# A change to a kernel

A Trainium2 kernel in raw Bass. Each change is traced through the code before it is run; then its result is given, and at the end why.

## The inputs

From the reference program:

~~~python
kernel_name = 'mk_vit_tower_d1_tok_img1024_r4_37e685'
~~~

The reference program's inputs, by name, type and shape:

~~~text
x: float32 [64, 3, 96, 96]
L0_tok_W: float32 [256, 768]
L0_tok_b: float32 [256]
L0_tok_cls_token: float32 [1, 1, 256]
L0_tok_pos_enc: float32 [1, 37, 256]
L0_attn_time_mix_k: float32 [256]
L0_attn_time_mix_v: float32 [256]
L0_attn_time_mix_r: float32 [256]
L0_attn_time_decay: float32 [256]
L0_attn_time_first: float32 [256]
L0_attn_Wk: float32 [256, 256]
L0_attn_Wv: float32 [256, 256]
L0_attn_Wr: float32 [256, 256]
L0_attn_Wo: float32 [256, 256]
L0_attn_ln_w: float32 [256]
L0_attn_ln_b: float32 [256]
L0_ffn_w_gate: float32 [704, 256]
L0_ffn_w_up: float32 [704, 256]
L0_ffn_w_down: float32 [256, 704]
~~~

## The kernel

This version passes the check below. Parts that the changes do not touch are left out, as marked.

~~~python
from contextlib import ExitStack
import concourse.bass as bass
from concourse import mybir
F32 = mybir.dt.float32
I32 = mybir.dt.int32
BF16 = mybir.dt.bfloat16
ALU = mybir.AluOpType
ACT = mybir.ActivationFunctionType
AX = mybir.AxisListType
P = 128
IMAGES, CH, SIDE, PATCH = 64, 3, 96, 16
NP = SIDE // PATCH
T = NP * NP + 1
C = 256
KC = C // P
FEAT = CH * PATCH * PATCH
FC = FEAT // P
INNER = 704
IC = -(-INNER // P)
# ... lines 20 to 58 stand in the diff
        def sb(name, shape, dt=F32):
            return ctx.enter_context(nc.sbuf_tensor(name, shape, dt))
        def sem(name):
            return ctx.enter_context(nc.semaphore(name))
        ident = sb("ident", [P, P])
        onehot = sb("onehot", [T, GT])
        pos = sb("pos", [T, C])
        pos_add = sb("pos_add", [T, C])
        vec = sb("vec", [P, 7, KC])
        one_minus = sb("one_minus", [P, 3, KC])
# ... lines 69 to 75 stand in the diff
        w_t = sb("w_t", [P, FC, C])
        att_t = sb("att_t", [P, 4, KC, C])
        gu_t = sb("gu_t", [P, KC, 2 * INNER])
        dn_t = sb("dn_t", [P, IC, C])
# ... lines 80 to 86 stand in the diff
        mixed = sb("mixed", [P, 3, KC, GT])
        r_sb = sb("r_sb", [P, KC, GT])
        s_sb = sb("s_sb", [P, HALF])
        sk_sb = sb("sk_sb", [P, HALF])
        skv_sb = sb("skv_sb", [P, HALF])
        rkv = sb("rkv", [P, KC, GT])
        h2 = sb("h2", [P, TILES, C])
        stats3 = sb("stats3", [P, TILES, 6])
        mv3 = sb("mv3", [P, TILES, 2])
        ln3 = sb("ln3", [P, TILES, 2])
# ... lines 97 to 113 left out
        res = sb("res", [P, TILES, C])
        banks = [ctx.enter_context(nc.psum_tensor(f"bank{i}", [P, 512], F32)) for i in range(8)]
        full = [sem(f"bank_full{i}") for i in range(8)]
        free = [sem(f"bank_free{i}") for i in range(8)]
        s_const = sem("constants_made")
        s_par = sem("small_parameters_loaded")
        s_w = sem("embed_weight_loaded")
        s_att = sem("mixing_weights_loaded")
        s_gu = sem("gate_up_loaded")
        s_dn = sem("down_loaded")
        s_x = sem("images_loaded")
# ... lines 125 to 130 left out
        s_bn1 = sem("ln1_stats_ready")
        s_ln1 = sem("ln1_step")
        s_z = sem("normed_ready")
        s_hu = sem("residual_ready")
        s_xt = sem("xt_ready")
        s_mix = sem("mix_own_part_ready")
        s_mixed = sem("mixed_ready")
        s_r = sem("receptance_ready")
        s_kv = sem("kv_step")
        s_bn3 = sem("ln3_step_vector")
        s_ln3 = sem("ln3_step_pool")
        s_xq = sem("x_quant_step")
        s_xdq = sem("x_dequantised")
        s_xdqt = sem("x_on_channels")
        s_silu = sem("silu_ready")
        s_hq = sem("h_quant_step")
        s_hdq = sem("h_dequantised")
# ... lines 148 to 188 stand in the diff
            nc.gpsimd.memset(onehot[:, :], 0.0).then_inc(s_const, 1)
            pool.wait_ge(s_const, 2)
            nc.gpsimd.affine_select(out=ident[:, :], in_=ident[:, :], compare_op=ALU.not_equal, fill=1.0,
                                    base=0, pattern=[[-1, P]], channel_multiplier=1).then_inc(s_const, 1)
# ... lines 193 to 267 stand in the diff
            act.dma_start(pos[:, :], pos_enc[0, :, :]).then_inc(s_par, 16)
            act.dma_start(pos_add[0:1, :], cls_token[0, :, :]).then_inc(s_par, 16)
            act.dma_start(pos_add[1:T, :], b.rearrange("(a n) -> a n", a=1).broadcast_to([T - 1, C])).then_inc(s_par, 16)
            for m, w in enumerate((w_gate, w_up)):
                act.dma_start(gu_nat[:, m, 0:IC - 1, :],
                              w[0:(IC - 1) * P, :].rearrange("(i p) c -> p i c", p=P)).then_inc(s_gu, 16)
# ... lines 274 to 318 stand in the diff
                    bank, used = b_bank(grp, "gu", j, p)
# ... lines 320 to 326 stand in the diff
                    src = banks[bank][:, 0:3 * P].rearrange("p (k n) -> p k n", k=3)
                    if half == 0:
                        nc.scalar.activation(h_dqt[:, j % 2, 0:3, 0:n], src[:, :, 0:n], ACT.Copy).then_inc(free[bank], 1)
                    else:
                        nc.scalar.activation(h_dqt[:, j % 2, 3:5, 0:n], src[:, 0:2, 0:n], ACT.Copy).then_inc(s_hdqt, 1)
                        nc.scalar.activation(h_dqt[0:IL, j % 2, 5, 0:n], src[0:IL, 2, 0:n], ACT.Copy).then_inc(free[bank], 1)
            def ffn_weights():
                n = 0
                for m in range(2):
                    for k in range(KC):
                        for lo, hi in ((0, 384), (384, INNER)):
# ... lines 338 to 340 left out
                            for c0, cn in PIECES:
                                s, e = max(lo, c0), min(hi, c0 + cn)
                                if s < e:
                                    parts.append((2 * c0 + m * cn + s - c0, s - lo, e - s))
                            for i, (d0, s0, w) in enumerate(parts):
                                ins = nc.scalar.activation(gu_t[:, k, d0:d0 + w], banks[bank][:, s0:s0 + w], ACT.Copy)
                                ins.then_inc(free[bank] if i == len(parts) - 1 else s_wt, 1)
                            n += 1
                for c0, c1 in ((0, 2), (2, 4), (4, 5), (5, 6)):
                    bank, used = b_pre(n)
                    act.wait_ge(full[bank], used + 1)
                    rows = IL if c1 == IC else P
# ... lines 353 to 385 stand in the diff
            nc.vector.tensor_tensor(pos[:, :], pos[:, :], pos_add[:, :], ALU.add).then_inc(s_pos, 1)
            nc.vector.memset(decay_t[:, :, :], 0.0).then_inc(s_prep, 1)
            dve.wait_ge(s_vec, 16)
            nc.vector.tensor_scalar(one_minus[:, :, :], vec[:, 0:3, :], -1.0, 1.0, ALU.mult, ALU.add).then_inc(s_prep, 1)
            dve.wait_ge(s_act, 1)
            dve.wait_ge(s_prep, 1)
            for k in range(KC):
                dt = decay_t[:, k, :].rearrange("p (i t) -> p i t", t=T)[:, :, 1:T]
                nc.vector.tensor_scalar(dt, dt, decay_sg[:, k:k + 1], None, ALU.add).then_inc(s_prep, 1)
# ... lines 395 to 422 left out
            def weight_quant(i):
                m = i // 2
                if i < 4:
                    dve.wait_ge(s_gu, 64)
                    n, nb = (P, (IC - 1) * XB) if i % 2 == 0 else (IL, XB)
                    src = (gu_nat[:, m, 0:IC - 1, :].rearrange("p i c -> p (i c)") if i % 2 == 0
                           else gu_nat[0:IL, m, IC - 1, :])
                else:
                    dve.wait_ge(s_dn, 16)
                    n, nb = P, KC * HB
                    src = dn_nat[:, :, :].rearrange("p d n -> p (d n)")
                w = nb * BLK
                base = i * WQ_STEPS
                if i:
                    dve.wait_ge(s_wq, base)
                grid(src, n, nb, w_sc[0:n, 0:nb], s_wq, base)
                grid_end(n, nb, w_q[0:n, 0:w], s_wq, base)
                dve.wait_ge(s_wq, base + 8)
                nc.vector.tensor_tensor(blocks(src), blocks(w_q[0:n, 0:w]),
# ... lines 442 to 486 stand in the diff
                nc.vector.tensor_tensor(h2[0:n, j, :], banks[bank][0:n, 0:C], hu[0:n, j, :], ALU.add).then_inc(free[bank], 1)
                dve.wait_ge(free[bank], used + 1)
                nc.vector.bn_stats(stats3[0:n, j, :], h2[0:n, j, :]).then_inc(s_bn3, 1)
# ... lines 490 to 497 stand in the diff
                                        ALU.subtract, ALU.mult).then_inc(s_xq, 1)
                dve.wait_ge(s_xq, base + 1)
                grid(u2[0:n, :], n, XB, x_sc[0:n, j, :], s_xq, base + 1)
# ... lines 501 to 507 stand in the diff
                    nc.vector.tensor_tensor(hid[0:n, c0:c0 + cn], banks[bank][0:n, cn:2 * cn],
# ... lines 509 to 555 stand in the diff
                bank, used = job
                if not (isinstance(used, int) and used == 0):
# ... lines 558 to 568 stand in the diff
                nc.tensor.matmul(ps[0:n, 0:C], onehot[:, j * P:j * P + n], pos[:, :], start=True, stop=False)
                for c in range(FC):
                    last = nc.tensor.matmul(ps[0:n, 0:C], patch_t[:, c, j * P:j * P + n], w_t[:, c, :],
# ... lines 572 to 595 stand in the diff
                    last = nc.tensor.matmul(ps[0:n, 0:C], rkv[:, k, j * P:j * P + n], att_t[:, 3, k, :],
# ... lines 597 to 610 stand in the diff
                    ps, done = take(b_bank(grp, "gu", j, p))
                    for k in range(KC):
                        last = nc.tensor.matmul(ps[0:n, 0:2 * cn], x_dqt[:, j, k, 0:n], gu_t[:, k, 2 * c0:2 * (c0 + cn)],
# ... lines 614 to 620 stand in the diff
                    for k in range(3):
                        c = 3 * half + k
                        rows = IL if c == IC - 1 else P
                        last = nc.tensor.transpose(ps[0:rows, k * P:k * P + n], h_dq[0:n, j % 2, c * P:c * P + rows],
# ... lines 625 to 631 stand in the diff
                ps, done = take(b_bank(grp, "dn", j))
                for c in range(IC):
                    rows = IL if c == IC - 1 else P
                    last = nc.tensor.matmul(ps[0:n, 0:C], h_dqt[0:rows, j % 2, c, 0:n], dn_t[0:rows, c, :],
                                            start=(c == 0), stop=(c == IC - 1))
                last.then_inc(done, 1)
            def ffn_weights():
                n = 0
                for m in range(2):
                    pe.wait_ge(s_wq, (2 * m + 2) * WQ_STEPS)
                    for k in range(KC):
                        for i0, i1 in ((0, 3), (3, IC)):
# ... lines 644 to 649 left out
                            last.then_inc(done, 1)
                            n += 1
                pe.wait_ge(s_wq, 5 * WQ_STEPS)
                for c0, c1 in ((0, 2), (2, 4), (4, 5), (5, 6)):
                    ps, done = take(b_pre(n))
                    for c in range(c0, c1):
                        rows = IL if c == IC - 1 else P
                        for d in range(KC):
                            last = nc.tensor.transpose(ps[0:rows, (c - c0) * C + d * P:(c - c0) * C + (d + 1) * P],
# ... lines 659 to 710 stand in the diff
        "b": inputs["L0_tok_b"], "cls_token": inputs["L0_tok_cls_token"], "pos_enc": inputs["L0_tok_pos_enc"],
        "w_gate": inputs["L0_ffn_w_gate"], "w_up": inputs["L0_ffn_w_up"], "w_down": inputs["L0_ffn_w_down"],
    }
def kernel(**inputs):
# ... lines 715 to 728 left out
~~~

## The check

Each version is built for the chip and then run in the instruction-level simulator with its race detector on. The run must end, and the outputs must be finite and agree with the reference within bounds. A version can fail by a data race, a semaphore race, a deadlock, NaN or inf, wrong values, a read of memory that it has not written, or a refusal by the build. The simulator fills memory that was never written with NaN and refuses most reads of bytes that still belong to an earlier tile.

## Change 1, to the kernel above

~~~diff
--- before.py
+++ after.py
@@ -20,39 +20,51 @@
 IL = INNER - (IC - 1) * P
 BLK = 16
 XB, HB = C // BLK, INNER // BLK
-GI = 16
-GROUPS = IMAGES // GI
+GI = 17
+GROUPS = -(-IMAGES // GI)
+LAST = GROUPS - 1
+GI_LAST = IMAGES - LAST * GI
 GT = GI * T
-HALF_I = GI // 2
-HALF = HALF_I * T
+GT_LAST = GI_LAST * T
+HALF = -(-GI // 2) * T
 TILES = -(-GT // P)
-TN = [min(P, GT - P * j) for j in range(TILES)]
 PIECES = [(0, 256), (256, 256), (512, 192)]
 NPC = len(PIECES)
 EPS = 1e-5
 BELOW_ONE = 1.0 - 2.0 ** -22
 MAGIC = float(2 ** 22)
 B_BANKS, A_BANKS = 5, 3
-A_JOBS = TILES + TILES + 3 * 2 * KC + TILES
-B_JOBS = TILES * (1 + NPC + 2 + 1)
 GU_JOBS = 2 * KC * 2
 DN_JOBS = 4
 B_PRE = GU_JOBS + DN_JOBS
+QUADS = [(0, 0), (1, 0), (0, 1), (1, 1)]
+def is_last(grp):
+    return isinstance(grp, int) and grp == LAST
+def tokens(grp):
+    return GT_LAST if is_last(grp) else GT
+def tiles(grp):
+    return -(-tokens(grp) // P)
+def tile(grp, j):
+    return min(P, tokens(grp) - P * j)
+def halves(grp):
+    images = tokens(grp) // T
+    cut = -(-images // 2) * T
+    return (0, cut), (cut, tokens(grp))
+def a_order(n):
+    order = [("em", i) for i in range(min(n, 4))] + [("zt", i) for i in range(3)]
+    order += ([("em", 4)] if n > 4 else []) + [("zt", i) for i in range(3, n)]
+    order += [(kind, q) for q in range(4) for kind in "rkv"]
+    return order + [("wo", i) for i in range(n)]
+def b_order(n):
+    order = [("xt", 0)]
+    for j in range(n + 1):
+        order += [("gu", j, p) for p in range(NPC)] if j < n else []
+        order += [("ht", j - 1, 0), ("ht", j - 1, 1), ("dn", j - 1)] if j >= 1 else []
+        order += [("xt", j + 1)] if j + 1 < n else []
+    return order
+A_JOBS, B_JOBS = len(a_order(TILES)), len(b_order(TILES))
 assert A_JOBS % A_BANKS == 0 and B_JOBS % B_BANKS == 0
-QUADS = [(0, 0), (1, 0), (0, 1), (1, 1)]
-def a_job(kind, i):
-    first = {"em": 0, "zt": TILES, "r": 2 * TILES, "kv": 2 * TILES + 4, "wo": 2 * TILES + 12}
-    return first[kind] + i
-def b_order():
-    order = []
-    for j in range(TILES + 1):
-        if j < TILES:
-            order += [("xt", j)] + [("gu", j, p) for p in range(NPC)]
-        if j >= 1:
-            order += [("ht", j - 1, 0), ("ht", j - 1, 1), ("dn", j - 1)]
-    return order
-B_ORDER = b_order()
-def build(nc, patches, w_embed, vectors, w_mix, b, cls_token, pos_enc, w_gate, w_up, w_down, out):
+def build(nc, patches, patches_last, w_embed, vectors, w_mix, b, cls_token, pos_enc, w_gate, w_up, w_down, out):
     out_v = out.rearrange("i t c -> (i t) c")
     ctx = ExitStack()
     with ctx:
@@ -69,7 +81,7 @@
         decay_sg = sb("decay_sg", [P, KC])
         first_e = sb("first_e", [P, KC])
         decay_t = sb("decay_t", [P, KC, HALF])
-        cst = sb("cst", [P, 4])
+        cst = sb("cst", [P, 8])
         mark = sb("mark", [P, 1])
         gu_nat = sb("gu_nat", [P, 2, IC, C])
         dn_nat = sb("dn_nat", [P, KC, INNER])
@@ -80,7 +92,8 @@
         patch_t = sb("patch_t", [P, FC, GT])
         stats1 = sb("stats1", [P, TILES, 6])
         mv1 = sb("mv1", [P, TILES, 2])
-        ln1 = sb("ln1", [P, TILES, 11])
+        var1 = sb("var1", [P, TILES, 2])
+        ln1 = sb("ln1", [P, TILES, 6])
         z = sb("z", [P, TILES, C])
         hu = sb("hu", [P, TILES, C])
         xt = sb("xt", [P, KC, GT])
@@ -148,41 +161,51 @@
         s_hdqt = sem("h_on_channels")
         s_out = sem("result_stored")
         def a_bank(grp, kind, i):
-            n = a_job(kind, i)
+            n = a_order(tiles(grp)).index((kind, i))
             return B_BANKS + n % A_BANKS, grp * (A_JOBS // A_BANKS) + n // A_BANKS
         def b_bank(grp, *job):
-            n = B_PRE + B_ORDER.index(job)
+            n = B_PRE + b_order(tiles(grp)).index(job)
             return n % B_BANKS, grp * (B_JOBS // B_BANKS) + n // B_BANKS
         def b_pre(n):
             return n % B_BANKS, n // B_BANKS
+        CREDIT = TILES
         WQ_STEPS = 9
         XQ_STEPS = 9
         HQ_STEPS = 8
         KV_STEPS = 2
-        LN1_STEPS = 11
-        LN3_STEPS = 2
+        LN1_STEPS = 4
+        LN3_STEPS = 1
         block = ctx.enter_context(nc.Block())
         @block.sync
         def _(sp):
             def load_patches(grp):
-                sp.dma_start(patch_t[:, :, :], patches[bass.ds(grp, 1), :, :, :].rearrange("o p c n -> p (o c) n")
-                             ).then_inc(s_x, 16)
-            def store(grp):
-                for j in range(TILES):
+                src = patches_last if is_last(grp) else patches[bass.ds(grp, 1), :, :, :].rearrange("o p c n -> p (o c) n")
+                sp.dma_start(patch_t[:, :, 0:tokens(grp)], src).then_inc(s_x, 16)
+            def store(grp, *js):
+                for j in js:
                     bank, used = b_bank(grp, "dn", j)
                     sp.wait_ge(free[bank], used + 1)
-                    sp.dma_start(out_v[bass.ds(grp * GT + j * P, TN[j]), :],
-                                 res[0:TN[j], j, :]).then_inc(s_out, 16)
+                    sp.dma_start(out_v[bass.ds(grp * GT + j * P, tile(grp, j)), :],
+                                 res[0:tile(grp, j), j, :]).then_inc(s_out, 16)
+            sp.sem_inc(s_out, 16 * CREDIT)
             sp.dma_start(w_t[:, :, :], w_embed).then_inc(s_w, 16)
             load_patches(0)
             sp.dma_start(att_t[:, :, :, :], w_mix).then_inc(s_att, 16)
-            with sp.Fori(0, GROUPS - 1) as g:
-                bank, used = a_bank(g, "em", TILES - 1)
+            def next_patches(grp, done):
+                bank, used = a_bank(done, "em", tiles(done) - 1)
                 sp.wait_ge(full[bank], used + 1)
-                load_patches(g + 1)
-                store(g)
-            store(GROUPS - 1)
-            sp.wait_ge(s_out, 16 * TILES * GROUPS)
+                load_patches(grp)
+            next_patches(1, 0)
+            with sp.Fori(0, LAST - 2) as g:
+                store(g, 0, 1)
+                next_patches(g + 2, g + 1)
+                store(g, *range(2, TILES))
+            store(LAST - 2, 0, 1)
+            next_patches(LAST, LAST - 1)
+            store(LAST - 2, *range(2, TILES))
+            store(LAST - 1, *range(TILES))
+            store(LAST, *range(tiles(LAST)))
+            sp.wait_ge(s_out, 16 * (CREDIT + TILES * LAST + tiles(LAST)))
         @block.gpsimd
         def _(pool):
             nc.gpsimd.memset(ident[:, :], 0.0).then_inc(s_const, 1)
@@ -193,75 +216,58 @@
             oh = onehot[:, :].rearrange("p (i t) -> p i t", t=T)
             nc.gpsimd.affine_select(out=oh, in_=oh, compare_op=ALU.not_equal, fill=1.0,
                                     base=0, pattern=[[0, GI], [-1, T]], channel_multiplier=1).then_inc(s_const, 1)
-            for i, value in enumerate((-0.5, EPS, -1.0, 1.0)):
+            for i, value in enumerate((-0.5, -0.5, -1.0, 1.0, 1.0, 1.0 + EPS, EPS, EPS * EPS)):
                 nc.gpsimd.memset(cst[:, i:i + 1], value).then_inc(s_const, 1)
-            pool.wait_ge(s_const, 8)
+            pool.wait_ge(s_const, 12)
             def small(out, in0, in1, op, step):
                 nc.gpsimd.tensor_tensor(out, in0, in1, op).then_inc(step, 1)
             def ln1_small(grp, j):
-                n = TN[j]
-                mean, var = mv1[0:n, j, 0:1], mv1[0:n, j, 1:2]
-                a, r1, w, nm, r12, nb, s1, nb1, w1, w2, r2 = [ln1[0:n, j, k:k + 1] for k in range(11)]
-                half, eps, neg, one = [cst[0:n, k:k + 1] for k in range(4)]
+                n = tile(grp, j)
                 base = (grp * TILES + j) * LN1_STEPS
-                pool.wait_ge(s_bn1, 2 * (grp * TILES + j) + 2)
-                small(a, var, eps, ALU.add, s_ln1)
-                small(nm, mean, neg, ALU.mult, s_ln1)
-                pool.wait_ge(s_ln1, base + 1)
-                small(r1, a, half, ALU.pow, s_ln1)
-                pool.wait_ge(s_ln1, base + 3)
-                small(w, var, r1, ALU.mult, s_ln1)
-                pool.wait_ge(s_ln1, base + 4)
-                small(w1, w, r1, ALU.mult, s_ln1)
-                pool.wait_ge(s_ln1, base + 5)
-                small(w2, w1, eps, ALU.add, s_ln1)
-                pool.wait_ge(s_ln1, base + 6)
-                small(r2, w2, half, ALU.pow, s_ln1)
-                pool.wait_ge(s_ln1, base + 7)
-                small(r12, r1, r2, ALU.mult, s_ln1)
-                pool.wait_ge(s_ln1, base + 8)
-                small(nb, nm, r12, ALU.mult, s_ln1)
-                small(s1, r1, one, ALU.add, s_ln1)
-                small(nb1, nm, r1, ALU.mult, s_ln1)
+                neg, one = cst[0:n, 2:3], cst[0:n, 3:4]
+                pool.wait_ge(s_bn1, 3 * (grp * TILES + j) + 3)
+                small(ln1[0:n, j, 0:2], var1[0:n, j, :], cst[0:n, 0:2], ALU.pow, s_ln1)
+                small(ln1[0:n, j, 2:3], mv1[0:n, j, 0:1], neg, ALU.mult, s_ln1)
+                pool.wait_ge(s_ln1, base + 2)
+                small(ln1[0:n, j, 3:5], ln1[0:n, j, 0:2], ln1[0:n, j, 2:3].broadcast_to([n, 2]), ALU.mult, s_ln1)
+                small(ln1[0:n, j, 5:6], ln1[0:n, j, 0:1], one, ALU.add, s_ln1)
             def ln3_small(grp, j):
-                n = TN[j]
-                base = (grp * TILES + j) * LN3_STEPS
-                pool.wait_ge(s_bn3, 2 * (grp * TILES + j) + 2)
-                small(ln3[0:n, j, 0:1], mv3[0:n, j, 1:2], cst[0:n, 1:2], ALU.add, s_ln3)
-                pool.wait_ge(s_ln3, base + 1)
+                n = tile(grp, j)
+                pool.wait_ge(s_bn3, 3 * (grp * TILES + j) + 3)
                 small(ln3[0:n, j, 1:2], ln3[0:n, j, 0:1], cst[0:n, 0:1], ALU.pow, s_ln3)
             def blocks(ap):
                 return ap.rearrange("p (k e) -> p k e", e=BLK)
             def x_dequant(grp, j):
-                n = TN[j]
+                n = tile(grp, j)
                 pool.wait_ge(s_xq, (grp * TILES + j + 1) * XQ_STEPS)
                 nc.gpsimd.tensor_tensor(blocks(x_dq[0:n, j, :]), blocks(x_q[0:n, j, :]),
                                         x_sc[0:n, j, :].unsqueeze(2).broadcast_to([n, XB, BLK]),
                                         ALU.mult).then_inc(s_xdq, 1)
             def h_dequant(grp, j):
-                n = TN[j]
+                n = tile(grp, j)
                 pool.wait_ge(s_hq, (grp * TILES + j + 1) * HQ_STEPS)
                 nc.gpsimd.tensor_tensor(blocks(h_dq[0:n, j % 2, :]), blocks(h_q[0:n, j % 2, :]),
                                         h_sc[0:n, j, :].unsqueeze(2).broadcast_to([n, HB, BLK]),
                                         ALU.mult).then_inc(s_hdq, 1)
-            def phase(a, bb):
-                if bb is not None:
-                    x_dequant(bb, 0)
-                for j in range(TILES):
+            def phase(a, b):
+                for j in range(-1, TILES):
+                    if b is not None:
+                        if j + 1 < tiles(b):
+                            x_dequant(b, j + 1)
+                        if 0 <= j < tiles(b):
+                            h_dequant(b, j)
                     if a is not None:
-                        for i in ((0, 1), (2, 3), (4,), (), ())[j]:
-                            ln1_small(a, i)
-                    if bb is not None:
-                        if j + 1 < TILES:
-                            x_dequant(bb, j + 1)
-                        h_dequant(bb, j)
+                        for i in {-1: (0, 1), 0: (2,), 1: (3,), 2: (4,)}.get(j, ()):
+                            if i < tiles(a):
+                                ln1_small(a, i)
                 if a is not None:
-                    for j in range(TILES):
+                    for j in range(tiles(a)):
                         ln3_small(a, j)
             phase(0, None)
-            with pool.Fori(0, GROUPS - 1) as g:
+            with pool.Fori(0, LAST - 1) as g:
                 phase(g + 1, g)
-            phase(None, GROUPS - 1)
+            phase(LAST, LAST - 1)
+            phase(None, LAST)
         @block.scalar
         def _(act):
             act.dma_start(vec[:, :, :], vectors).then_inc(s_vec, 16)
@@ -274,45 +280,47 @@
                 act.dma_start(gu_nat[0:IL, m, IC - 1, :], w[(IC - 1) * P:INNER, :]).then_inc(s_gu, 16)
             act.dma_start(dn_nat[:, :, :], w_down.rearrange("(d p) n -> p d n", p=P)).then_inc(s_dn, 16)
             def norm(grp, j):
-                n = TN[j]
+                n = tile(grp, j)
                 bank, used = a_bank(grp, "em", j)
                 act.wait_ge(s_ln1, (grp * TILES + j + 1) * LN1_STEPS)
                 nc.scalar.activation(z[0:n, j, :], banks[bank][0:n, 0:C], ACT.Identity,
-                                     scale=ln1[0:n, j, 4:5], bias=ln1[0:n, j, 5:6]).then_inc(s_z, 1)
+                                     scale=ln1[0:n, j, 1:2], bias=ln1[0:n, j, 4:5]).then_inc(s_z, 1)
                 nc.scalar.activation(hu[0:n, j, :], banks[bank][0:n, 0:C], ACT.Identity,
-                                     scale=ln1[0:n, j, 6:7], bias=ln1[0:n, j, 7:8]).then_inc(free[bank], 1)
+                                     scale=ln1[0:n, j, 5:6], bias=ln1[0:n, j, 3:4]).then_inc(free[bank], 1)
             def affine(grp, j):
-                n = TN[j]
+                n = tile(grp, j)
                 bank, used = a_bank(grp, "zt", j)
                 act.wait_ge(full[bank], used + 1)
                 nc.scalar.activation(xt[:, 0, j * P:j * P + n], banks[bank][:, 0:n], ACT.Identity,
                                      scale=vec[:, 3, 0:1], bias=vec[:, 4, 0:1]).then_inc(s_xt, 1)
                 nc.scalar.activation(xt[:, 1, j * P:j * P + n], banks[bank][:, P:P + n], ACT.Identity,
                                      scale=vec[:, 3, 1:2], bias=vec[:, 4, 1:2]).then_inc(free[bank], 1)
-            def own_parts(grp):
-                bank, used = a_bank(grp, "zt", TILES - 1)
+            def own_parts(grp, hf):
+                lo, hi = halves(grp)[hf]
+                bank, used = a_bank(grp, "zt", min(-(-hi // P), tiles(grp)) - 1)
                 act.wait_ge(free[bank], used + 1)
-                for m in range(3):
+                for m in (2, 0, 1):
                     for k in range(KC):
-                        nc.scalar.activation(mixed[:, m, k, :], xt[:, k, :], ACT.Copy,
+                        nc.scalar.activation(mixed[:, m, k, lo:hi], xt[:, k, lo:hi], ACT.Copy,
                                              scale=vec[:, m, k:k + 1]).then_inc(s_mix, 1)
-            def receptance(grp):
-                for i, (d, hf) in enumerate(QUADS):
-                    bank, used = a_bank(grp, "r", i)
-                    act.wait_ge(full[bank], used + 1)
-                    nc.scalar.activation(r_sb[:, d, hf * HALF:(hf + 1) * HALF], banks[bank][:, 0:HALF],
-                                         ACT.Sigmoid).then_inc(free[bank], 1)
+            def receptance(grp, i):
+                d, hf = QUADS[i]
+                lo, hi = halves(grp)[hf]
+                bank, used = a_bank(grp, "r", i)
+                act.wait_ge(full[bank], used + 1)
+                nc.scalar.activation(r_sb[:, d, lo:hi], banks[bank][:, 0:hi - lo], ACT.Tanh,
+                                     scale=0.5).then_inc(free[bank], 1)
             def x_out(grp, j):
-                n = TN[j]
+                n = tile(grp, j)
                 bank, used = b_bank(grp, "xt", j)
                 act.wait_ge(full[bank], used + 1)
                 nc.scalar.activation(x_dqt[:, j, :, 0:n],
                                      banks[bank][:, 0:KC * P].rearrange("p (k n) -> p k n", k=KC)[:, :, 0:n],
                                      ACT.Copy).then_inc(free[bank], 1)
             def silus(grp, j):
-                n = TN[j]
+                n = tile(grp, j)
                 if not (isinstance(grp, int) and grp == 0 and j == 0):
-                    before = (grp, j - 1) if j else (grp - 1, TILES - 1)
+                    before = (grp, j - 1) if j else (grp - 1, tiles(grp - 1) - 1)
                     bank, used = b_bank(before[0], "gu", before[1], NPC - 1)
                     act.wait_ge(free[bank], used + 1)
                 for p, (c0, cn) in enumerate(PIECES):
@@ -320,7 +328,7 @@
                     act.wait_ge(full[bank], used + 1)
                     nc.scalar.activation(silu[0:n, c0:c0 + cn], banks[bank][0:n, 0:cn], ACT.Silu).then_inc(s_silu, 1)
             def h_out(grp, j):
-                n = TN[j]
+                n = tile(grp, j)
                 for half in range(2):
                     bank, used = b_bank(grp, "ht", j, half)
                     act.wait_ge(full[bank], used + 1)
@@ -353,33 +361,53 @@
                     nc.scalar.activation(dn_t[0:rows, c0:c1, :].rearrange("p c n -> p (c n)"),
                                          banks[bank][0:rows, 0:(c1 - c0) * C], ACT.Copy).then_inc(free[bank], 1)
                     n += 1
-            def phase(a, bb):
-                for j in range(TILES + 1):
-                    if bb is not None and j < TILES:
-                        x_out(bb, j)
+            def phase(a, b):
+                for j in range(-1, TILES + 1):
+                    if b is not None and 0 <= j < tiles(b):
+                        silus(b, j)
                     if a is not None:
-                        for i in ((0, 1), (2, 3), (4,), (), (), ())[j]:
-                            norm(a, i)
-                        for i in ((), (0, 1), (2, 3, 4), (), (), ())[j]:
-                            affine(a, i)
+                        if j == -1:
+                            norm(a, 0)
+                            norm(a, 1)
+                        if j == 3:
+                            if tiles(a) > 4:
+                                affine(a, 4)
+                            receptance(a, 0)
+                        if j == 4:
+                            receptance(a, 2)
+                    if b is not None:
+                        if 1 <= j <= tiles(b):
+                            h_out(b, j - 1)
+                        if j + 1 < tiles(b):
+                            x_out(b, j + 1)
+                    if a is not None:
+                        if j == 0:
+                            norm(a, 2)
+                        if j == 1:
+                            affine(a, 0)
+                            norm(a, 3)
+                            affine(a, 1)
+                            affine(a, 2)
+                            own_parts(a, 0)
                         if j == 2:
-                            own_parts(a)
+                            if tiles(a) > 4:
+                                norm(a, 4)
+                            affine(a, 3)
                         if j == 3:
-                            receptance(a)
-                    if bb is not None:
-                        if j < TILES:
-                            silus(bb, j)
-                        if j >= 1:
-                            h_out(bb, j - 1)
-                if bb is None:
+                            own_parts(a, 1)
+                            receptance(a, 1)
+                        if j == 4:
+                            receptance(a, 3)
+                if b is None:
                     ffn_weights()
             act.wait_ge(s_vec, 16)
             nc.scalar.activation(decay_sg[:, :], vec[:, 5, :], ACT.Sigmoid).then_inc(s_act, 1)
             nc.scalar.activation(first_e[:, :], vec[:, 6, :], ACT.Exp).then_inc(s_act, 1)
             phase(0, None)
-            with act.Fori(0, GROUPS - 1) as g:
+            with act.Fori(0, LAST - 1) as g:
                 phase(g + 1, g)
-            phase(None, GROUPS - 1)
+            phase(LAST, LAST - 1)
+            phase(None, LAST)
         @block.vector
         def _(dve):
             dve.wait_ge(s_par, 48)
@@ -442,45 +470,53 @@
                                         w_sc[0:n, 0:nb].unsqueeze(2).broadcast_to([n, nb, BLK]),
                                         ALU.mult).then_inc(s_wq, 1)
             def stats1_(grp, j):
-                n = TN[j]
+                n = tile(grp, j)
                 bank, used = a_bank(grp, "em", j)
                 dve.wait_ge(full[bank], used + 1)
                 nc.vector.bn_stats(stats1[0:n, j, :], banks[bank][0:n, 0:C]).then_inc(s_bn1, 1)
-                dve.wait_ge(s_bn1, 2 * (grp * TILES + j) + 1)
+                base = 3 * (grp * TILES + j)
+                dve.wait_ge(s_bn1, base + 1)
                 nc.vector.memset(mark[:, :], 0.0)
                 nc.vector.bn_aggr(mv1[0:n, j, :], stats1[0:n, j, :]).then_inc(s_bn1, 1)
-            def mix(grp):
-                for m in range(3):
+                dve.wait_ge(s_bn1, base + 2)
+                nc.vector.scalar_tensor_tensor(var1[0:n, j, :], cst[0:n, 4:6], mv1[0:n, j, 1:2], cst[0:n, 6:8],
+                                               ALU.mult, ALU.add).then_inc(s_bn1, 1)
+            def mix(grp, hf):
+                lo, hi = halves(grp)[hf]
+                for i, m in enumerate((2, 0, 1)):
                     for k in range(KC):
-                        dve.wait_ge(s_mix, grp * 6 + m * KC + k + 1)
-                        own = mixed[:, m, k, :].rearrange("p (i t) -> p i t", t=T)[:, :, 1:T]
-                        prev = xt[:, k, :].rearrange("p (i t) -> p i t", t=T)[:, :, 0:T - 1]
+                        dve.wait_ge(s_mix, grp * 12 + hf * 6 + i * KC + k + 1)
+                        own = mixed[:, m, k, lo:hi].rearrange("p (i t) -> p i t", t=T)[:, :, 1:T]
+                        prev = xt[:, k, lo:hi].rearrange("p (i t) -> p i t", t=T)[:, :, 0:T - 1]
                         nc.vector.scalar_tensor_tensor(own, prev, one_minus[:, m, k:k + 1], own,
                                                        ALU.mult, ALU.add).then_inc(s_mixed, 1)
             def kv(grp, i):
                 d, hf = QUADS[i]
-                kb, ku = a_bank(grp, "kv", 2 * i)
-                vb, vu = a_bank(grp, "kv", 2 * i + 1)
+                lo, hi = halves(grp)[hf]
+                kb, ku = a_bank(grp, "k", i)
+                vb, vu = a_bank(grp, "v", i)
                 rb, ru = a_bank(grp, "r", i)
                 base = (grp * 4 + i) * KV_STEPS
-                sl = slice(hf * HALF, (hf + 1) * HALF)
-                K, V = banks[kb][:, 0:HALF], banks[vb][:, 0:HALF]
+                w = hi - lo
+                K, V = banks[kb][:, 0:w], banks[vb][:, 0:w]
                 dve.wait_ge(full[kb], ku + 1)
-                nc.vector.tensor_tensor_scan(s_sb[:, :], decay_t[:, d, :], K, 0.0, ALU.mult, ALU.add).then_inc(s_kv, 1)
+                nc.vector.tensor_tensor_scan(s_sb[:, 0:w], decay_t[:, d, 0:w], K, 0.0,
+                                             ALU.mult, ALU.add).then_inc(s_kv, 1)
                 dve.wait_ge(s_kv, base + 1)
-                nc.vector.scalar_tensor_tensor(sk_sb[:, :], s_sb[:, :], first_e[:, d:d + 1], K,
+                nc.vector.scalar_tensor_tensor(sk_sb[:, 0:w], s_sb[:, 0:w], first_e[:, d:d + 1], K,
                                                ALU.mult, ALU.add).then_inc(free[kb], 1)
                 dve.wait_ge(free[kb], ku + 1)
                 dve.wait_ge(full[vb], vu + 1)
-                nc.vector.tensor_tensor(skv_sb[:, :], sk_sb[:, :], V, ALU.mult).then_inc(free[vb], 1)
+                nc.vector.scalar_tensor_tensor(skv_sb[:, 0:w], sk_sb[:, 0:w], 0.5, V,
+                                               ALU.mult, ALU.mult).then_inc(free[vb], 1)
                 dve.wait_ge(free[vb], vu + 1)
                 dve.wait_ge(free[rb], ru + 1)
-                nc.vector.tensor_tensor(rkv[:, d, sl], skv_sb[:, :], r_sb[:, d, sl], ALU.mult).then_inc(s_kv, 1)
-                dve.wait_ge(s_kv, base + 2)
+                nc.vector.scalar_tensor_tensor(rkv[:, d, lo:hi], r_sb[:, d, lo:hi], 1.0, skv_sb[:, 0:w],
+                                               ALU.add, ALU.mult).then_inc(s_kv, 1)
             def add_mixing(grp, j):
-                n = TN[j]
+                n = tile(grp, j)
                 bank, used = a_bank(grp, "wo", j)
-                base = 2 * (grp * TILES + j)
+                base = 3 * (grp * TILES + j)
                 hb, hu_ = a_bank(grp, "em", j)
                 dve.wait_ge(free[hb], hu_ + 1)
                 dve.wait_ge(full[bank], used + 1)
@@ -490,8 +526,10 @@
                 dve.wait_ge(s_bn3, base + 1)
                 nc.vector.memset(mark[:, :], 0.0)
                 nc.vector.bn_aggr(mv3[0:n, j, :], stats3[0:n, j, :]).then_inc(s_bn3, 1)
+                dve.wait_ge(s_bn3, base + 2)
+                nc.vector.tensor_scalar(ln3[0:n, j, 0:1], mv3[0:n, j, 1:2], EPS, None, ALU.add).then_inc(s_bn3, 1)
             def x_quant(grp, j):
-                n = TN[j]
+                n = tile(grp, j)
                 base = (grp * TILES + j) * XQ_STEPS
                 dve.wait_ge(s_ln3, (grp * TILES + j + 1) * LN3_STEPS)
                 nc.vector.tensor_scalar(u2[0:n, :], h2[0:n, j, :], mv3[0:n, j, 0:1], ln3[0:n, j, 1:2],
@@ -501,7 +539,7 @@
                 grid_end(n, XB, x_q[0:n, j, :], s_xq, base + 1)
                 dve.wait_ge(s_xq, base + 9)
             def hidden(grp, j):
-                n = TN[j]
+                n = tile(grp, j)
                 for p, (c0, cn) in enumerate(PIECES):
                     bank, used = b_bank(grp, "gu", j, p)
                     dve.wait_ge(s_silu, NPC * (grp * TILES + j) + p + 1)
@@ -509,47 +547,60 @@
                                             silu[0:n, c0:c0 + cn], ALU.mult).then_inc(free[bank], 1)
                 dve.wait_ge(free[bank], used + 1)
             def h_quant(grp, j):
-                n = TN[j]
+                n = tile(grp, j)
                 base = (grp * TILES + j) * HQ_STEPS
                 grid(hid[0:n, :], n, HB, h_sc[0:n, j, :], s_hq, base)
                 grid_end(n, HB, h_q[0:n, j % 2, :], s_hq, base)
                 dve.wait_ge(s_hq, base + 8)
             def result(grp, j):
-                n = TN[j]
+                n = tile(grp, j)
                 bank, used = b_bank(grp, "dn", j)
                 if j == 0:
-                    dve.wait_ge(s_out, grp * (16 * TILES))
+                    dve.wait_ge(s_out, (grp + 1) * (16 * TILES))
                 dve.wait_ge(full[bank], used + 1)
                 nc.vector.tensor_tensor(res[0:n, j, :], banks[bank][0:n, 0:C], h2[0:n, j, :], ALU.add).then_inc(free[bank], 1)
-            def phase(a, bb):
-                if bb is not None:
-                    x_quant(bb, 0)
-                for j in range(TILES + 1):
+            def phase(a, b):
+                for j in range(-1, TILES + 1):
+                    if b is not None and j + 1 < tiles(b):
+                        x_quant(b, j + 1)
                     if a is not None:
-                        for i in ((0, 1), (2, 3), (4,), (), (), ())[j]:
-                            stats1_(a, i)
-                            if bb is None:
-                                weight_quant(i)
+                        if j == -1:
+                            stats1_(a, 0)
+                            stats1_(a, 1)
+                        if j == 2:
+                            mix(a, 0)
+                        if j == 4:
+                            kv(a, 1)
+                    if b is not None and 0 <= j < tiles(b):
+                        hidden(b, j)
+                        h_quant(b, j)
+                    if a is not None:
+                        for i in {0: (2,), 1: (3,), 2: (4,)}.get(j, ()):
+                            if i < tiles(a):
+                                stats1_(a, i)
                         if j == 3:
-                            mix(a)
-                    if bb is not None:
-                        if j + 1 < TILES:
-                            x_quant(bb, j + 1)
-                        if j < TILES:
-                            hidden(bb, j)
-                            h_quant(bb, j)
-                        if j >= 1:
-                            result(bb, j - 1)
+                            kv(a, 0)
+                        if j == 4:
+                            kv(a, 2)
+                    if b is not None and 1 <= j <= tiles(b):
+                        result(b, j - 1)
                     if a is not None:
-                        for i in ((), (), (), (), (0, 1), (2, 3))[j]:
-                            kv(a, i)
+                        if j == 3:
+                            mix(a, 1)
+                        if j == 4:
+                            add_mixing(a, 0)
+                            add_mixing(a, 1)
+                            kv(a, 3)
+                    if b is None and j >= 0 and j < 5:
+                        weight_quant(j)
                 if a is not None:
-                    for j in range(TILES):
+                    for j in range(2, tiles(a)):
                         add_mixing(a, j)
             phase(0, None)
-            with dve.Fori(0, GROUPS - 1) as g:
+            with dve.Fori(0, LAST - 1) as g:
                 phase(g + 1, g)
-            phase(None, GROUPS - 1)
+            phase(LAST, LAST - 1)
+            phase(None, LAST)
         @block.tensor
         def _(pe):
             def take(job):
@@ -558,11 +609,11 @@
                     pe.wait_ge(free[bank], used)
                 return banks[bank], full[bank]
             def embed(grp, j):
-                n = TN[j]
+                n = tile(grp, j)
                 if j == 0:
                     pe.wait_ge(s_x, (grp + 1) * 16)
                     if isinstance(grp, int):
-                        pe.wait_ge(s_const, 8)
+                        pe.wait_ge(s_const, 12)
                         pe.wait_ge(s_pos, 1)
                         pe.wait_ge(s_w, 16)
                 ps, done = take(a_bank(grp, "em", j))
@@ -572,24 +623,25 @@
                                             start=False, stop=(c == FC - 1))
                 last.then_inc(done, 1)
             def z_turn(grp, j):
-                n = TN[j]
+                n = tile(grp, j)
                 pe.wait_ge(s_z, grp * TILES + j + 1)
                 ps, done = take(a_bank(grp, "zt", j))
                 for k in range(KC):
                     last = nc.tensor.transpose(ps[:, k * P:k * P + n], z[0:n, j, k * P:(k + 1) * P], ident[0:n, 0:n])
                 last.then_inc(done, 1)
-            def project(grp, kind, i, m, d, hf):
-                if hf == 0 or True:
-                    pe.wait_ge(s_mixed, grp * 6 + KC * (m + 1))
-                ps, done = take(a_bank(grp, kind, i))
-                for k in range(KC):
-                    last = nc.tensor.matmul(ps[:, 0:HALF], att_t[:, m, k, d * P:(d + 1) * P],
-                                            mixed[:, m, k, hf * HALF:(hf + 1) * HALF],
-                                            start=(k == 0), stop=(k == KC - 1))
-                last.then_inc(done, 1)
+            def project(grp, i):
+                d, hf = QUADS[i]
+                lo, hi = halves(grp)[hf]
+                for n, (kind, m) in enumerate((("r", 2), ("k", 0), ("v", 1))):
+                    pe.wait_ge(s_mixed, grp * 12 + hf * 6 + KC * (n + 1))
+                    ps, done = take(a_bank(grp, kind, i))
+                    for k in range(KC):
+                        last = nc.tensor.matmul(ps[:, 0:hi - lo], att_t[:, m, k, d * P:(d + 1) * P],
+                                                mixed[:, m, k, lo:hi], start=(k == 0), stop=(k == KC - 1))
+                    last.then_inc(done, 1)
             def mix_out(grp, j):
-                n = TN[j]
-                need = 2 if (j + 1) * P <= HALF else 4
+                n = tile(grp, j)
+                need = 2 if j * P + n <= halves(grp)[0][1] else 4
                 pe.wait_ge(s_kv, (grp * 4 + need) * KV_STEPS)
                 ps, done = take(a_bank(grp, "wo", j))
                 for k in range(KC):
@@ -597,14 +649,14 @@
                                             start=(k == 0), stop=(k == KC - 1))
                 last.then_inc(done, 1)
             def x_turn(grp, j):
-                n = TN[j]
+                n = tile(grp, j)
                 pe.wait_ge(s_xdq, grp * TILES + j + 1)
                 ps, done = take(b_bank(grp, "xt", j))
                 for k in range(KC):
                     last = nc.tensor.transpose(ps[:, k * P:k * P + n], x_dq[0:n, j, k * P:(k + 1) * P], ident[0:n, 0:n])
                 last.then_inc(done, 1)
             def gate_up(grp, j):
-                n = TN[j]
+                n = tile(grp, j)
                 bank, used = b_bank(grp, "xt", j)
                 pe.wait_ge(free[bank], used + 1)
                 for p, (c0, cn) in enumerate(PIECES):
@@ -614,7 +666,7 @@
                                                 start=(k == 0), stop=(k == KC - 1))
                     last.then_inc(done, 1)
             def h_turn(grp, j):
-                n = TN[j]
+                n = tile(grp, j)
                 pe.wait_ge(s_hdq, grp * TILES + j + 1)
                 for half in range(2):
                     ps, done = take(b_bank(grp, "ht", j, half))
@@ -625,7 +677,7 @@
                                                    ident[0:n, 0:n])
                     last.then_inc(done, 1)
             def down(grp, j):
-                n = TN[j]
+                n = tile(grp, j)
                 for half in range(2):
                     bank, used = b_bank(grp, "ht", j, half)
                     pe.wait_ge(free[bank], used + 1)
@@ -659,52 +711,73 @@
                                                        dn_nat[:, d, c * P:c * P + rows], ident[:, :])
                     last.then_inc(done, 1)
                     n += 1
-            def phase(a, bb):
+            def phase(a, b):
+                if a is not None:
+                    embed(a, 0)
+                if b is not None:
+                    x_turn(b, 0)
+                if a is not None:
+                    embed(a, 1)
                 for j in range(TILES + 1):
-                    if bb is not None and j < TILES:
-                        x_turn(bb, j)
+                    if b is not None and j < tiles(b):
+                        gate_up(b, j)
                     if a is not None:
-                        for i in ((0, 1), (2, 3), (4,), (), (), ())[j]:
-                            embed(a, i)
-                    if bb is not None and j < TILES:
-                        gate_up(bb, j)
+                        if j == 1:
+                            embed(a, 3)
+                        if j == 2 and tiles(a) > 4:
+                            embed(a, 4)
+                        if j == 3:
+                            if tiles(a) > 4:
+                                z_turn(a, 4)
+                            if b is None:
+                                pe.wait_ge(s_att, 16)
+                            project(a, 0)
+                        if j == 4:
+                            project(a, 2)
+                    if b is not None:
+                        if 1 <= j <= tiles(b):
+                            h_turn(b, j - 1)
+                            down(b, j - 1)
+                        if j + 1 < tiles(b):
+                            x_turn(b, j + 1)
                     if a is not None:
-                        for i in ((), (0, 1), (2, 3, 4), (), (), ())[j]:
-                            z_turn(a, i)
-                        if bb is None and j == 2:
-                            pe.wait_ge(s_att, 16)
+                        if j == 0:
+                            embed(a, 2)
+                        if j == 1:
+                            for i in range(3):
+                                z_turn(a, i)
+                        if j == 2:
+                            z_turn(a, 3)
                         if j == 3:
-                            for i, (d, hf) in enumerate(QUADS):
-                                project(a, "r", i, 2, d, hf)
-                    if bb is not None and j >= 1:
-                        h_turn(bb, j - 1)
-                        down(bb, j - 1)
-                    if a is not None:
-                        for i in ((), (), (), (), (0, 1), (2, 3))[j]:
-                            d, hf = QUADS[i]
-                            project(a, "kv", 2 * i, 0, d, hf)
-                            project(a, "kv", 2 * i + 1, 1, d, hf)
+                            project(a, 1)
+                        if j == 4:
+                            project(a, 3)
+                            mix_out(a, 0)
+                            mix_out(a, 1)
                 if a is not None:
-                    for j in range(TILES):
+                    for j in range(2, tiles(a)):
                         mix_out(a, j)
-                    if bb is None:
+                    if b is None:
                         ffn_weights()
             phase(0, None)
-            with pe.Fori(0, GROUPS - 1) as g:
+            with pe.Fori(0, LAST - 1) as g:
                 phase(g + 1, g)
-            phase(None, GROUPS - 1)
+            phase(LAST, LAST - 1)
+            phase(None, LAST)
 def _layout(inputs):
     import numpy as np
     def on_contraction(w):
         return w.T.reshape(-1, P, w.shape[0]).transpose(1, 0, 2)
-    x = inputs["x"].reshape(GROUPS, GI, CH, NP, PATCH, NP, PATCH).transpose(0, 2, 4, 6, 1, 3, 5)
-    x = x.reshape(GROUPS, FC, P, GI, NP * NP)
-    patches = np.zeros((GROUPS, P, FC, GI, T), x.dtype)
-    patches[:, :, :, :, 1:] = x.transpose(0, 2, 1, 3, 4)
+    x = inputs["x"].reshape(IMAGES, CH, NP, PATCH, NP, PATCH).transpose(1, 3, 5, 0, 2, 4)
+    x = x.reshape(FC, P, IMAGES, NP * NP)
+    patches = np.zeros((P, FC, IMAGES, T), x.dtype)
+    patches[:, :, :, 1:] = x.transpose(1, 0, 2, 3)
+    whole = patches[:, :, :LAST * GI].reshape(P, FC, LAST, GT).transpose(2, 0, 1, 3)
     att = {n: inputs["L0_attn_" + n] for n in ("time_mix_k", "time_mix_v", "time_mix_r", "ln_w", "ln_b",
                                                "time_decay", "time_first", "Wk", "Wv", "Wr", "Wo")}
     return {
-        "patches": patches.reshape(GROUPS, P, FC, GT),
+        "patches": whole,
+        "patches_last": patches[:, :, LAST * GI:].reshape(P, FC, GT_LAST),
         "w_embed": on_contraction(inputs["L0_tok_W"]),
         "vectors": np.stack([v.reshape(KC, P) for v in list(att.values())[:7]]).transpose(2, 0, 1),
         "w_mix": np.stack([on_contraction(w) for w in list(att.values())[7:]], axis=1),
~~~

### Trace

1. Hunks in order.
- Constants: `GI = 17`, `LAST`, per-group `tokens`, `tiles`, `tile`, `halves`. New job lists `a_order` and `b_order` index the PSUM banks.
- Buffers: `cst` widens to 8, `var1` is new, `ln1` shrinks to 6; everything sized by GT or HALF grows.
- Sync: `patches_last`, `CREDIT`, `next_patches`, split `store`; touches `s_x` and `s_out`.
- Pool: twelve constants, a two-wide `ln1_small`, a one-step `ln3_small`, a new phase order.
- Scalar: other `ln1` columns, `own_parts` by half, Tanh in place of Sigmoid, a new phase order.
- Vector: `var1` step, `mix` by half, `kv` with the 0.5 and +1 terms and no last wait, `result` with the credit, a new phase order.
- Tensor: `project` per quadrant, new `mix_out` need, new phase order.
- Layout: the patches are split into whole groups and a last part.

2. Numbers. T=37, so GT=629, GROUPS=4, LAST=3, GI_LAST=13, GT_LAST=481, HALF=9*37=333, TILES=5 with a last tile of 117. The last group has 4 tiles, the last of 97. `a_order(5)` has 5+5+12+5=27 jobs, 9 per A bank; `b_order(5)` has 35, 7 per B bank. The assert holds. A 333-column output fits one 512-column bank. Output rows end at 3*629+481=2368=64*37.

3. Space. Growth is about 37 columns in `patch_t` (888 bytes) and `mixed` (888 bytes), about 300 bytes in each of `xt`, `rkv`, `r_sb` and `decay_t`, and about 150 in `onehot` and each of the three HALF buffers, near 3.5 KB in all. The full total cannot be formed because several declarations are left out; the growth is small.

4. Sync trips. `next_patches(1, 0)` waits on em 4 of group 0. The loop runs g=0 only: `store(0, 0, 1)`, `next_patches(2, 1)`, `store(0, 2..4)`. Then come group 1, load 3, groups 2 and 3. Does DVE's `wait_ge(s_out, (grp + 1) * (16 * TILES))` ever lack a store? Group 0 needs 80, which is the credit; group 1 needs 160, the credit plus five stores of group 0, whose only gate, em 4 of group 1, is filled in phase(1, 0). The final wait is 16*(5+15+4)=384, which matches. The Trainium skill's page on DMA asks for a dedicated semaphore that is 0 at first DMA use; `sp.sem_inc(s_out, 16 * CREDIT)` breaks that advice. Whether the check objects cannot be read from the code, so this stays a mild doubt.

5. LN1. The pool waits for `3 * (grp * TILES + j) + 3`, and DVE makes three increments per tile: stats, aggregate, `var1`. `var1` holds var+EPS and (1+EPS)*var+EPS*EPS. Since r1*r2 equals 1/sqrt(var+EPS*(var+EPS)), column 1 is the double norm, correct. Column 3 is -mean*r1, column 4 is -mean*r12, column 5 is r1+1. `norm` uses 1 and 4 for `z`, 5 and 3 for `hu`. Four increments match `LN1_STEPS = 4`. DVE reads `cst` from the pool; its first such read follows `full` of em 0, which PE issued after `s_const` reached 12, so the bytes are written.

6. Receptance. Sigmoid is 0.5*(tanh(x/2)+1). `skv` carries 0.5 and `rkv` computes (r+1)*skv, so the value agrees. `skv` has one PSUM input, V.

7. B banks. PE issues xt0, gu0, xt1, gu1, ht0, dn0, xt2, which is `b_order`. For the last group n=4, j=4 does ht3 and dn3. The order agrees.

8. A banks, written out for n=5. Indices: em0-3 are 0-3, zt0-2 are 4-6, em4 is 7, zt3 and zt4 are 8 and 9, then r0 10, k0 11, v0 12, r1 13, k1 14, v1 15, r2 16, k2 17, v2 18, r3 19, k3 20, v3 21, wo0 22 to wo4 26. The bank is 5 + index%3. PE's issue order agrees: embed 0,1,2,3, turns 0-2, embed 4, turns 3 and 4, projects 0-3, outputs 0-4.

9. First phase, `phase(0, None)`, up to j=3. em3 needs em0 freed (`norm(0)`), zt1 needs `norm(2)`, zt2 needs `norm(3)`, em4 needs `affine(0)`; ACT does these at j=-1, 0 and 1. `mix(a, 0)` on DVE at j=2 needs `own_parts(a, 0)`, which waits zt index 2 freed, reached at ACT j=1 after `stats1_(a, 3)` at DVE j=1. r0 needs em4 freed: `stats1_(a, 4)` at DVE j=2, after that mix, then `norm(a, 4)`. v0 needs `affine(a, 4)`, r1 needs `receptance(a, 0)`, k1 needs k0 freed by `kv(a, 0)`. All move.

10. Next, j=4. DVE: `kv(a, 1)`, `kv(a, 2)`, then
`add_mixing(a, 0)`, `add_mixing(a, 1)`, `kv(a, 3)`.
PE: `project(a, 2)`, `project(a, 3)`, `mix_out(a, 0)`, `mix_out(a, 1)`. Can both output tiles be ready before `kv(a, 3)`? The data allows it: tile 1 ends at 256, at most 333, so `need` is 2 and `s_kv` reaches 4 after `kv(a, 1)`. The banks must be checked separately.

11. wo0 is index 22, bank 6, used 7. `take` runs `pe.wait_ge(free[bank], used)`. The jobs before it in that bank are 1, 4, 7, 10, 13, 16, 19; the seventh is r3, freed by ACT's `receptance(a, 3)`, which depends on PE only. So wo0 is written and `add_mixing(a, 0)` proceeds.

12. wo1 is index 23, bank 7, used 7. Earlier jobs there are 2, 5, 8, 11, 14, 17, 20, and the seventh is k3. k3 is freed only by the `sk_sb` instruction of `kv(a, 3)`, `.then_inc(free[kb], 1)`. On DVE that stands after `add_mixing(a, 1)`, which waits `dve.wait_ge(full[bank], used + 1)`, that is full of bank 7 at 8. That eighth increment is wo1's own. PE sits at free of bank 7 >= 7 with six increments; DVE sits at full >= 8 with seven. DVE's queue is in order, so `kv(a, 3)` cannot pass the wait. This is a closed cycle on every schedule, met in group 0.

13. Could something else raise either semaphore? In `free` of bank 7 the seven increments belong to em2, zt1, zt3, k0, k1, k2, k3, one each; nothing else raises it before wo1 is filled. The wait in `take` is not skipped, since used is 7. For the last group, n=4, wo1 is index 21 and shares its bank with k3 at index 18, the same cycle.

14. Remaining places. Dropping `dve.wait_ge(s_kv, base + 2)` leaves the next `kv` covered by its own `base + 1`, which counts all earlier steps. `s_mix` and `s_mixed` count 12 per group in the order 2, 0, 1 on ACT, DVE and PE alike.

15. Weighing. The credit on a DMA semaphore is only a doubt; the PE/DVE cycle on bank 7 at j=4 of the first phase is certain and comes before any store. The forecast is that the run stops with Tensor waiting for k3's bank and Vector waiting for wo1.

Verdict before the run: it deadlocks (chance of passing: 3 in 100).

### Result

The version deadlocked.

~~~text
DeadlockException: Deadlock detected!
simulate(): machine quiescent with 36 timeline(s) still parked — deadlock:
  core 0 I-1037: parked on SemWait { wait: SyncWait { sync_type: semaphore, id: 107, ant_name: Some("bank_full7"), wait_mode: sem_ge_imm, wait_value: Some(8), wait_reg: None }, receive_overhead_ns: 7 }
  core 0 I-161: parked on SemWait { wait: SyncWait { sync_type: semaphore, id: 138, ant_name: Some("ln3_step_vector"), wait_mode: sem_ge_imm, wait_value: Some(6), wait_reg: None }, receive_overhead_ns: 35 }
[cut]
~~~

## Trying a fix

Step 12 found this cycle. Vector's `add_mixing(a, 1)` is parked on `bank_full7` at 8; the Pool wait on `ln3_step_vector` at 6 is tile 1's `ln3_small`, behind it. The list is cut. With `a_order` as it stands, the repair must free k3's bank before Vector awaits wo1.

~~~diff
--- before.py
+++ after.py
@@ -590,6 +590,6 @@
                         if j == 4:
                             add_mixing(a, 0)
+                            kv(a, 3)
                             add_mixing(a, 1)
-                            kv(a, 3)
                     if b is None and j >= 0 and j < 5:
                         weight_quant(j)
~~~

With `kv(a, 3)` ahead of `add_mixing(a, 1)`, k3 is released before Vector waits for wo1, also in the four-tile last group. `add_mixing(a, 0)` may stay first, since wo0 needs only r3's release by Scalar. No count or buffer changes. Later phases were never reached, so a fault there may still show; their bank orders, walked through for five and four tiles, close no cycle. Chance of passing: 86 in 100.

The patched version passed the check.

The run confirms the cure for the simulator, and the version was not run on a chip. The swap gives up only an order that the bank rules out: wo1 cannot be written before `kv(a, 3)` frees k3. Tensor's order is unchanged, and on Vector tile 0 stays ahead of `kv(a, 3)`. By the code, putting `add_mixing(a, 1)` into the closing loop would break the cycle too; that was not run. "wo0 needs only r3's release" holds for its bank: `mix_out` also waits `pe.wait_ge(s_kv, ...)`, met after `kv(a, 1)`.

## Why change 1 failed

The rule comes from the code: an engine waits in program order, so where one engine both frees a bank's earlier holder and waits on that bank's next fill, the freeing instruction must stand first. Before the change every `kv` preceded every `add_mixing` of its group. A chip would likely hang too: the Trainium skill's TensorE page calls the Vector queue strict FIFO, and the same counts apply.

The trace in hindsight. Step 12 decided it, with the right bank and job; step 13's list of seven jobs and its last-group case recount correctly.

Step 4 is false in "whose only gate, em 4 of group 1": `store(0, 0, 1)` comes before `next_patches(2, 1)`, and every store also waits `sp.wait_ge(free[bank], used + 1)`. Its conclusion that group 1 gets 160 stands. Step 11's "depends on PE only" is true only of the wait inside `receptance(a, 3)`: Tensor writes r3 after v2, and v2's bank must first be freed of v1 by `kv(a, 1)` on Vector. That stands before `add_mixing(a, 0)`, so the step's conclusion holds. Step 1's "twelve constants" is a miscount without effect: `cst` gets eight values, and twelve is the count that `s_const` reaches with the four steps for `ident` and `onehot`.

The doubt about `sp.sem_inc(s_out, 16 * CREDIT)` was no fault for this check, since the patched version keeps that line and passes; the pass does not show how a chip takes it. Step 3 left its total open because declarations are left out; the build got through to simulation.

To carry over. When a change moves a consumer ahead of other work on an in-order engine, list for its PSUM bank the previous job in the rotation, and find the instruction that frees that job. If it is on the same engine, it must stand before the consumer's wait; if it is on another engine, it must not depend on anything behind that wait.
